# A change to a kernel

A Trainium2 kernel in raw Bass for eight cores. Each change is traced through the code before it is run; then its result is given, and at the end why.

## The inputs

From the reference program:

~~~python
kernel_name = 'mk_decoder_preln_d1_seqx_r2_50cb2d'
~~~

The reference program's inputs, by name, type and shape, before any split over the cores:

~~~text
x: float32 [2, 2048, 512]
ctx_768: float32 [2, 128, 384]
L0_attn_ln1_w: float32 [512]
L0_attn_ln2_w: float32 [512]
L0_attn_time_decay: float32 [512]
L0_attn_time_first: float32 [512]
L0_attn_time_mix_k: float32 [512]
L0_attn_time_mix_v: float32 [512]
L0_attn_time_mix_r: float32 [512]
L0_attn_W_key: float32 [512, 512]
L0_attn_W_value: float32 [512, 512]
L0_attn_W_recept: float32 [512, 512]
L0_attn_W_out: float32 [512, 512]
L0_attn_time_mix_k2: float32 [512]
L0_attn_time_mix_r2: float32 [512]
L0_attn_W_key2: float32 [512, 2048]
L0_attn_W_value2: float32 [2048, 512]
L0_attn_W_recept2: float32 [512, 512]
L0_xattn_Wq: float32 [512, 1024]
L0_xattn_Wk: float32 [384, 1024]
L0_xattn_Wv: float32 [384, 1024]
L0_xattn_Wo: float32 [1024, 512]
L0_xattn_bo: float32 [512]
L0_ffn_w_gate: float32 [2048, 512]
L0_ffn_w_up: float32 [2048, 512]
L0_ffn_w_down: float32 [512, 2048]
~~~

## The kernel

This version passes the check below. Parts that the changes do not touch are left out, as marked.

~~~python
import numpy as np
import concourse.bass as bass
from concourse import mybir
ALU = mybir.AluOpType
ACT = mybir.ActivationFunctionType
F32 = mybir.dt.float32
F32R = mybir.dt.float32r
BF16 = mybir.dt.bfloat16
AX_X = mybir.AxisListType.X
CORES = 8
P = 128
D = 512
KT = D // P
SEQS = 2
SEQ = 2048
PER_SEQ = CORES // SEQS
OWN = SEQ // PER_SEQ
TT = OWN // P
HALO = 2
CH = 512
PRE = (SEQ - OWN) // CH
ROWS = PRE * CH + HALO + OWN
HEADS = 16
# ... lines 24 to 28 left out
PAIRS = HEADS // 2
# ... lines 30 to 33 left out
IT = INNER // P
NI = INNER // D
EPS_LN = 1e-5
EPS_RMS = 1e-6
CLIP = 20.0
E_CLIP = 485165195.40979
E_UNCLIP = 2.061153622438558e-09
MAGIC = 1.5 * 2.0 ** 23
FLOOR = 1e-5
SCALE = DH ** -0.5
N = [CH] * PRE + [HALO + OWN // 2, OWN // 2]
CHUNKS = len(N)
START = [sum(N[:c]) for c in range(CHUNKS)]
TILES = [list(range(KT * c, KT * c + KT)) for c in range(PRE)] + [[12, 13, 14], [15, 16]]
NTILES = 17
FIRST_OWN_TILE = 12
COLUMN = [[P * i for i in range(KT)]] * PRE + [[0, HALO, HALO + P], [0, P]]
OUT_COLUMN = {0: (PRE, 0), 1: (PRE, HALO), 2: (PRE, HALO + P), 3: (PRE + 1, 0), 4: (PRE + 1, P)}
SHARES = [2, 2, 2, 3, 3]
SPLITS = [KT * s for s in SHARES]
# ... lines 54 to 71 left out
def wait(eng, sem, value):
    if value > 0:
        eng.wait_ge(sem, value)
def build_program(nc, t):
# ... lines 76 to 88 left out
    ident = small("ident", [P, P])
# ... lines 90 to 96 left out
    nothing = small("nothing", [P, 1])
# ... lines 98 to 161 left out
    cmx_hi, at = fixed("cm_x_hi", [P, KT, OWN], F32R, at)
    cmx_lo, at = fixed("cm_x_lo", [P, KT, OWN], F32R, at)
    k0 = at
    k_hi, k_lo = [None, None], [None, None]
    for i in range(2):
        k_hi[i], at = fixed(f"cm_k_hi{i}", [P, KT, OWN], F32R, at)
        k_lo[i], at = fixed(f"cm_k_lo{i}", [P, KT, OWN], F32R, at)
    rl, at = fixed("cm_rl", [P, 2, OWN], F32, at)
    cm_hT, mx_at = fixed("cm_hT", [P, KT, OWN + 1], F32, k0)
    cm_mx = [fixed(f"cm_mx{i}", [P, OWN], F32, mx_at + i * OWN * 4)[0] for i in range(3)]
    cm_mx += [fixed(f"cm_mx{i + 3}", [P, OWN], F32, at - 2 * OWN * 4 + i * OWN * 4)[0] for i in range(2)]
    assert mx_at + 3 * OWN * 4 <= k0 + 2 * KT * OWN * 4
    CMX = len(cm_mx)
    kv0 = at
    kb_hi, at = fixed("xa_kb_hi", [P, PAIRS, 2, KEYS], F32R, kv0)
    kb_lo, at = fixed("xa_kb_lo", [P, PAIRS, 2, KEYS], F32R, at)
    vb_hi, at = fixed("xa_vb_hi", [P, PAIRS, 2, P], F32R, at)
    vb_lo, kv_end = fixed("xa_vb_lo", [P, PAIRS, 2, P], F32R, at)
    at = work
    xa_xl, _ = fixed("xa_xl", [P, TT, D], F32, at)
    E, at = fixed("xa_E", [P, SLOTS, GH, KEYS], F32, at)
    xx0 = at
    xa_hi, at = fixed("xa_x_hi", [P, KT, OWN], F32R, xx0)
    xa_lo, at = fixed("xa_x_lo", [P, KT, OWN], F32R, at)
    q_hi, at = fixed("xa_q_hi", [P, PAIRS, OWN], F32R, at)
    q_lo, at = fixed("xa_q_lo", [P, PAIRS, OWN], F32R, at)
# ... lines 188 to 191 left out
    xqT, at = fixed("ff_xqT", [P, KT, OWN], BF16, at)
    S, at = fixed("ff_S", [P, 2, D], F32, at)
# ... lines 194 to 197 left out
    ps = nc.alloc_psum_tensor("ps", [P, 8, D], F32).ap()
# ... lines 199 to 202 left out
    K, V, R, O, KEY0, CK, REC, KEY1, VAL0, KEY2, VAL1, KEY3, VAL2, VAL3, CV, Q0, Q1, O0, O1 = range(19)
    KEY = [KEY0, KEY1, KEY2, KEY3]
    VAL = [VAL0, VAL1, VAL2, VAL3]
    source = {K: cols_panel(t["w_key"], 0), V: cols_panel(t["w_value"], 0), R: cols_panel(t["w_recept"], 0),
              O: cols_panel(t["w_out"], 0), REC: cols_panel(t["w_recept2"], 0),
              Q0: cols_panel(t["w_q"], 0), Q1: cols_panel(t["w_q"], 1),
              O0: rows_panel(t["w_o"], 0), O1: rows_panel(t["w_o"], 1)}
# ... lines 210 to 212 left out
    split_order = [K, V, R, O, KEY0, REC, KEY1, VAL0, KEY2, VAL1, KEY3, VAL2, VAL3, Q0, Q1, O0, O1]
    place_in_order = {n: i for i, n in enumerate(split_order)}
# ... lines 215 to 220 left out
    for i, n in enumerate(split_order[2:5]):
        stream += [("w", n), ("m", i)]
    stream += [("m", i) for i in range(3, MAGS_TM)] + [("w", n) for n in (REC, KEY1, VAL0, KEY2)]
    AFTER_KEY = [[("m", 6)], [("w", VAL1)], [("w", KEY3)], [("w", VAL2)], [("m", 7)], [("w", VAL3)], [("m", 8)],
                 [("m", 9)], [("m", 10)], [("m", 11)], [("w", Q0)], [("w", Q1), ("w", O0)]]
    stream += [e for es in AFTER_KEY for e in es] + [("w", O1)]
    assert len(stream) == len(split_order) + 3 * NI and len(AFTER_KEY) == IT - KT
    stream += [("f", i) for i in range(3 * NI)]
    raw_at = {e: i for i, e in enumerate(stream)}
    FF_AFTER = [CV, Q0, Q1]
# ... lines 231 to 235 left out
    for i, p_at in enumerate((ring0 + ff_slot[2] * SLOT, xx0)):
        p_hi[i], p_at = fixed(f"xa_p_hi{i}", [P, GH, OWN], F32R, p_at)
        p_lo[i], _ = fixed(f"xa_p_lo{i}", [P, GH, OWN], F32R, p_at)
    ctx_k, _ = fixed("xa_ctx_k", [P, CT, HEADS * DH], F32, ring0 + (CK % RING) * SLOT)
    ctx_v, _ = fixed("xa_ctx_v", [P, CT, HEADS * DH], F32, ring0 + (CV % RING) * SLOT)
# ... lines 241 to 255 left out
    mag_done, total_done, mean_done = sem("mag_done"), sem("total_done"), sem("mean_done")
# ... lines 257 to 279 left out
    rec_done, gate_done = sem("rec_done"), sem("gate_done")
    val_done, gv_done, x1_done = sem("val_done"), sem("gv_done"), sem("x1_done")
    kv_zeroed, ctx_done, kv_hi_done, kv_done = sem("kv_zeroed"), sem("ctx_done"), sem("kv_hi_done"), sem("kv_done")
    xa_stats, xa_scales, xa_norm_done = sem("xa_stats"), sem("xa_scales"), sem("xa_norm_done")
    xa_T_done, xa_hi_done, xa_lo_done = sem("xa_T_done"), sem("xa_hi_done"), sem("xa_lo_done")
    q_done, qhi_done, qlo_done = sem("q_done"), sem("qhi_done"), sem("qlo_done")
# ... lines 286 to 289 left out
    ff_stats, ff_scales, ff_norm_done = sem("ff_stats"), sem("ff_scales"), sem("ff_norm_done")
    xscale, xround, xq_done = sem("xscale"), sem("xround"), sem("xq_done")
    xqT_ready, xqT_done = sem("xqT_ready"), sem("xqT_done")
    g_done, u_done, silu_done, prod_done = sem("g_done"), sem("u_done"), sem("silu_done"), sem("prod_done")
    hmag, hfloor, hscale, hround = sem("hmag"), sem("hfloor"), sem("hscale"), sem("hround")
    hq_done, hT_ready, hT2_done = sem("hq_done"), sem("hT_ready"), sem("hT2_done")
# ... lines 296 to 302 stand in the diff
    LNW, DECAY, FIRST, MIXES = 0, 1, 2, 3
    LNW2, MIXES2 = 6, 7
    def bank(i):
        return ps[:, i, :]
    def tm_pT(c, k):
        if c == CHUNKS - 1:
            return ps[:, k // 2, k % 2 * N[c]:(k % 2 + 1) * N[c]]
        return ps[:, (0, 1, 6, 7)[k], 0:N[c]]
    pK = [bank(2), bank(3)]
    pV = ps[:, 4:6, :]
    pR = bank(6)
    pOut = [bank(i) for i in (7, 0, 1, 2, 3)]
    cm_halo = bank(4)
    cm_pT = [bank(i) for i in (5, 0, 1, 7)]
    cm_pK = [bank(4), bank(3)]
    cm_pR = [bank(5), bank(7)]
# ... lines 319 to 325 stand in the diff
    pW = [bank(0), bank(1)]
    xa_out = [bank(i) for i in (4, 3, 2, 7)]
    pG = [bank(0), bank(1)]
    pU = [bank(4), bank(3)]
    ff_pT = [bank(i).bitcast(BF16).rearrange("p (a n) -> p a n", n=P) for i in (5, 6)]
# ... lines 331 to 337 stand in the diff
        return x[:, o:o + n]
    def mx_part(c, n):
        return mx[:, n * N[c]:(n + 1) * N[c]]
    def ek_pair(c, h):
        n, o = N[c], 2 * h * N[c] if c >= PRE else 0
        return ek[:, o:o + 2 * n].rearrange("p (m n) -> p m n", m=2)
# ... lines 344 to 348 left out
    with nc.Block() as block:
        @block.sync
        def _(sp):
            x = t["x"]
            def load_x(c):
                s = c % 2
                wait(sp, T_done, KT * (c - 1))
# ... lines 356 to 398 left out
            sp.wait_ge(*panel_used[CK - RING])
# ... lines 400 to 402 left out
            sp.dma_start(x_own[:, :, :], x[r0:r0 + OWN, :].rearrange("(t p) f -> p t f", p=P)).then_inc(own_in, 16)
# ... lines 404 to 407 left out
            sp.wait_ge(*panel_used[CV - RING])
# ... lines 409 to 416 left out
        def _(pool):
# ... lines 418 to 424 left out
            g.memset(ident[:, :], 0.0).then_inc(ident_done, 1)
            pool.wait_ge(ident_done, 1)
            g.affine_select(out=ident[:, :], in_=ident[:, :], compare_op=ALU.not_equal, fill=1.0,
# ... lines 428 to 430 left out
            g.tensor_copy(identb[:, :], ident[:, :]).then_inc(ident_done, 1)
# ... lines 432 to 434 left out
            def tm_scales(c):
                tl = slice(TILES[c][0], TILES[c][-1] + 1)
# ... lines 437 to 440 left out
                link.mark(g.tensor_scalar(s[4], var, 1.0 + EPS_RMS, EPS_RMS * EPS_LN, ALU.mult, ALU.add))
                link.mark(g.tensor_tensor(s[5], zero[:, 0:n], m, ALU.subtract))
# ... lines 443 to 445 left out
                g.tensor_tensor(s[3], s[2], s[5], ALU.mult).then_inc(scale_done, 1)
                if c >= PRE:
# ... lines 448 to 451 left out
                    link.mark(g.tensor_tensor(s[1], s[5], s[0], ALU.mult))
            def tm_layernorm(c):
                link.settle()
                for i, tile in enumerate(TILES[c]):
                    g.tensor_scalar(xt[:, tile - FIRST_OWN_TILE, :], xi[:, c % 2, i, :], sc[:, 0, tile:tile + 1],
                                    sc[:, 1, tile:tile + 1], ALU.mult, ALU.add).then_inc(xn_done, 1)
# ... lines 458 to 461 left out
            def tm_gated(c, h):
                pair = 2 * (c - PRE) + h
                pool.wait_ge(num_done, pair + 1)
                for m in range(2):
                    pool.wait_ge(recip_y, 2 * pair + m + 1)
                    y = num[c - PRE][:, 2 * h + m, 0:N[c]]
                    g.tensor_tensor(y, y, den[h][:, m, 0:N[c]], ALU.mult).then_inc(y_done, 1)
            def tm_y_low(c, h):
                for m in range(2):
                    k = 2 * h + m
                    pool.wait_ge(yhi_done, KT * (c - PRE) + k + 1)
                    g.tensor_tensor(y_lo[c - PRE][:, k, 0:N[c]], num[c - PRE][:, k, 0:N[c]],
                                    y_hi[c - PRE][:, k, 0:N[c]].bitcast(F32), ALU.subtract).then_inc(ylo_done, 1)
# ... lines 475 to 526 left out
            def quantised(i):
# ... lines 528 to 530 left out
                else:
                    pool.wait_ge(pv_done, PAIRS - 2)
# ... lines 533 to 543 left out
            for u in range(UNITS):
                pool.wait_ge(recip_done, u + 1)
                e = E[:, u % SLOTS, :, :]
                g.tensor_tensor(e, e, sm[:, u % SLOTS, :].unsqueeze(2).broadcast_to([P, GH, KEYS]),
                                ALU.mult).then_inc(prob_done, 1)
# ... lines 549 to 553 left out
            def round_x(tt):
                pool.wait_ge(xround, tt + 1)
                g.tensor_scalar(xq[:, tt, :], ff_xl[:, tt, :], 1.0, -MAGIC, ALU.mult, ALU.add).then_inc(xq_done, 1)
# ... lines 557 to 561 left out
            for tt in range(TT):
# ... lines 563 to 565 left out
                for n in range(2 if tt < TT - 1 else 1):
                    pool.wait_ge(hround, 2 * tt + n + 1)
                    wait(pool, hT_ready, 2 * (tt - 2) + n + 1)
# ... lines 569 to 572 left out
        def _(act):
# ... lines 574 to 577 left out
            s.activation(ew[:, :], ew[:, :], ACT.Exp, scale=-1.0).then_inc(ew_done, 1)
            def weight_high(n):
                i = raw_at[("w", n)]
                act.wait_ge(raw_in[i % RAW], 16 * (i // RAW + 1))
                if n >= RING:
                    act.wait_ge(*panel_used[n - RING])
                s.activation(w_hi[n % RING][:, :, :], raw[i % RAW][:, :, :], ACT.Copy).then_inc(hi_done, 1)
            def tm_normalise(c):
                act.wait_ge(scale_done, c + 1)
                for i, tile in enumerate(TILES[c]):
# ... lines 588 to 591 left out
                    s.activation(xi[:, c % 2, i, :], xi[:, c % 2, i, :], ACT.Identity, bias=sc[:, 3, tile:tile + 1],
                                 scale=sc[:, 2, tile:tile + 1]).then_inc(hp_done, 1)
            def tm_transposed(c):
                n = N[c]
                if c:
                    act.wait_ge(mx_done, SPLIT0[c])
                    s.activation(hT[:, :, 0], hT[:, :, N[c - 1]], ACT.Copy).then_inc(shift_done, 1)
# ... lines 599 to 604 left out
                for k in range(KT):
                    act.wait_ge(T_done, KT * c + k + 1)
                    s.activation(hT[:, k, 1:n + 1], tm_pT(c, k), ACT.Copy,
                                 scale=vec[:, LNW, k:k + 1]).then_inc(hT_done, 1)
                    tm_part(c, k)
            def tm_part(c, n):
                i, k = n // KT, n % KT
                s.activation(mx_part(c, n), tm_pT(c, k), ACT.Copy,
                             scale=gain[:, i, k:k + 1]).then_inc(part_done, 1)
# ... lines 614 to 616 left out
            def tm_highs(c, i):
                done = [k_done, v_done, r_done][i]
                for k in range(KT):
                    n = i * KT + k
                    act.wait_ge(mx_done, SPLIT0[c] + n + 1)
                    if k == 0:
                        if i < 2:
                            wait(act, done, KT * c)
# ... lines 625 to 628 left out
                    s.activation(x_part(x_hi, c, i, k), mx_part(c, n), ACT.Copy).then_inc(xhi_done, 1)
# ... lines 630 to 639 left out
            def tm_receptance(c, m):
                if c >= PRE:
                    act.wait_ge(r_done, KT * (c - PRE) + m + 1)
                    s.activation(er[m // 2][:, m % 2, 0:N[c]], pR[:, 0:N[c]], ACT.Exp,
                                 scale=-1.0).then_inc(er_done, 1)
# ... lines 645 to 649 left out
            def tm_y_high(c, h):
                for m in range(2):
                    k = 2 * h + m
                    act.wait_ge(y_done, KT * (c - PRE) + k + 1)
                    s.activation(y_hi[c - PRE][:, k, 0:N[c]], num[c - PRE][:, k, 0:N[c]], ACT.Copy).then_inc(yhi_done, 1)
            tm_normalise(0)
            weight_high(K)
            tm_transposed(0)
            tm_highs(0, 0)
            weight_high(V)
# ... lines 660 to 664 left out
            for c in range(CHUNKS - 1):
# ... lines 666 to 677 left out
                if not own:
                    weight_high(next(weights))
# ... lines 680 to 710 left out
            weight_high(REC)
            for gi, (a, b) in enumerate(CM_GROUPS):
                act.wait_ge(cm_scales, 4 * (gi + 1))
                for j in range(a, b):
                    s.activation(cm_hp[:, j, :], xt[:, j, :], ACT.Copy,
                                 scale=cm_sc[:, 0, j:j + 1]).then_inc(cm_hp_done, 1)
            def cm_part(n):
                wait(act, cm_xlo_done, n - CMX + 1)
                s.activation(cm_mx[n % CMX][:, :], cm_pT[n % KT], ACT.Copy,
                             scale=gain[:, 3 + n // KT, n % KT:n % KT + 1]).then_inc(cm_part_done, 1)
            def cm_high(n):
                act.wait_ge(cm_mx_done, n + 1)
                dest = cmx_hi if n < KT else k_hi[1]
                s.activation(dest[:, n % KT, :], cm_mx[n % CMX][:, :], ACT.Copy).then_inc(cm_xhi_done, 1)
            for n in range(KT + 2):
                if n < KT:
                    act.wait_ge(cm_T_done, n + 1)
                    s.activation(cm_hT[:, n, 1:OWN + 1], cm_pT[n], ACT.Copy,
                                 scale=vec[:, LNW2, n:n + 1]).then_inc(cm_hT_done, 1)
# ... lines 730 to 734 left out
            def kv_high(part):
                act.wait_ge(kv_zeroed, 2 * part + 2)
                for b in range(2):
                    act.wait_ge(ctx_done, 2 * part + b + 1)
                    for hi, _, src in context_blocks(part, b, ctx_banks[part][b], kb_hi, kb_lo, vb_hi, vb_lo):
                        s.activation(hi, src, ACT.Copy).then_inc(kv_hi_done, 1)
            def cm_k_high(m):
                act.wait_ge(sq_done, m + 1)
                if m == KT:
                    act.wait_ge(rec_done, TT)
                if m >= 2 * KT and m % KT == 0:
                    act.wait_ge(*panel_used[VAL[m // KT - 2]])
                s.activation(k_hi[m // KT % 2][:, m % KT, :], rl[:, m % 2, :], ACT.Copy).then_inc(khi_done, 1)
            for n in range(KT, 2 * KT):
                cm_high(n)
            weight_high(KEY1)
            weight_high(VAL0)
            for m in range(IT):
                cm_k_high(m)
                for kind, n in AFTER_KEY[m - KT] if m >= KT else ():
                    weight_high(n) if kind == "w" else magnitudes(n)
                if m == KT - 1:
                    act.wait_ge(base_done, TT)
                    for tt in range(TT):
                        act.wait_ge(rec_done, tt + 1)
                        s.activation(gate[:, tt, :], cm_pR[tt % 2], ACT.Sigmoid).then_inc(gate_done, 1)
                        if tt == 1:
# ... lines 762 to 780 stand in the diff
                    act.wait_ge(pT_done, u - SLOTS + 1)
                for h in range(GH):
                    ins = s.activation(E[:, u % SLOTS, h, :], pS[u % 4][:, h, :], ACT.Exp,
                                       bias=nm[:, u % SLOTS, h:h + 1], accum_out=sm[:, u % SLOTS, h:h + 1])
                ins.then_inc(exp_done, 1)
            def p_high(u):
                gq, tt = u // TT, u % TT
                act.wait_ge(pT_done, u + 1)
                if u == 0:
                    act.wait_ge(*panel_used[Q1])
                if tt == 0:
                    wait(act, pv_done, 2 * (gq - 1))
                s.activation(p_hi[gq % 2][:, :, tt * P:(tt + 1) * P], pP[u % 2], ACT.Copy).then_inc(phi_done, 1)
            def o_high(i):
                act.wait_ge(pv_done, i + 1)
                s.activation(q_hi[:, i, :], pW[i % 2], ACT.Copy).then_inc(ohi_done, 1)
            def raise_late(i):
                j = raw_at[("f", i)]
                w = raw[j % RAW][:, :, :]
                act.wait_ge(raw_in[j % RAW], 16 * (j // RAW + 1))
# ... lines 801 to 808 stand in the diff
                if u < UNITS:
                    exponentials(u)
                elif u == UNITS:
                    s.activation(nothing[:, :], zero[:, 0:1], ACT.Silu)
                if 0 <= u - LAG < UNITS:
                    p_high(u - LAG)
# ... lines 815 to 818 left out
            def ff_normalise(tt):
                act.wait_ge(ff_scales, 4 * (tt + 1))
                s.activation(ff_xl[:, tt, :], xt[:, 1 + tt, :], ACT.Identity, bias=ln_sc[:, 1, 1, tt:tt + 1],
                             scale=ln_sc[:, 1, 0, tt:tt + 1]).then_inc(ff_norm_done, 1)
            def ff_scale_x(tt):
                act.wait_ge(xscale, XSC * (tt + 1))
                s.activation(ff_xl[:, tt, :], ff_xl[:, tt, :], ACT.Identity, bias=magic[:, :],
                             scale=xs[:, 2, tt:tt + 1]).then_inc(xround, 1)
# ... lines 827 to 833 left out
            def silu(tt, n):
                i = NI * tt + n
                act.wait_ge(g_done, i + 1)
                wait(act, prod_done, i - 1)
                s.activation(S[:, n % 2, :], pG[n % 2], ACT.Silu, scale=xs[:, 3, tt:tt + 1]).then_inc(silu_done, 1)
            def scale_h(tt):
                act.wait_ge(hscale, 4 * (tt + 1))
                for n in range(2 if tt < TT - 1 else 1):
                    hs_ = slice(n * INNER // 2, (n + 1) * INNER // 2)
                    s.activation(G[:, tt % 2, hs_], G[:, tt % 2, hs_], ACT.Identity, bias=magic[:, :],
                                 scale=hs[:, tt % 2, 2:3]).then_inc(hround, 1)
            def take_h(tt):
                for n in range(2 if tt < TT - 1 else 1):
                    act.wait_ge(hT_ready, 2 * tt + n + 1)
                    if n == 0:
                        wait(act, down_done, tt)
                    s.activation(hT2[:, n * IT // 2:(n + 1) * IT // 2, :], pH[n], ACT.Copy).then_inc(hT2_done, 1)
# ... lines 851 to 862 left out
        def _(dve):
# ... lines 864 to 867 left out
            v.tensor_tensor(gain[:, 0:3, :], vec[:, MIXES:MIXES + 3, :],
                            vec[:, LNW:LNW + 1, :].broadcast_to([P, 3, KT]), ALU.mult).then_inc(tables_done, 1)
            v.tensor_tensor(gain[:, 3:5, :], vec[:, MIXES2:MIXES2 + 2, :],
                            vec[:, LNW2:LNW2 + 1, :].broadcast_to([P, 2, KT]), ALU.mult).then_inc(tables_done, 1)
            v.tensor_scalar(rest[:, 0:3, :], vec[:, MIXES:MIXES + 3, :], -1.0, 1.0, ALU.mult,
                            ALU.add).then_inc(tables_done, 1)
            v.tensor_scalar(rest[:, 3:5, :], vec[:, MIXES2:MIXES2 + 2, :], -1.0, 1.0, ALU.mult,
                            ALU.add).then_inc(tables_done, 1)
            stat = Chain(dve, stats)
            def tm_statistics(c):
# ... lines 878 to 885 left out
                for i, tile in enumerate(TILES[c]):
                    stat.mark(v.bn_aggr(mv[:, tile, :], st[:, i, :]))
                assert stat.k == stats_after(c)
            def weight_low(n):
                i = raw_at[("w", n)]
                dve.wait_ge(hi_done, place_in_order[n] + 1)
                v.tensor_tensor(w_lo[n % RING][:, :, :], raw[i % RAW][:, :, :],
                                w_hi[n % RING][:, :, :].bitcast(F32), ALU.subtract).then_inc(lo_done, 1)
            def tm_mix(c, parts):
                wait(dve, shift_done, c)
                for n in parts:
# ... lines 897 to 899 left out
                    v.scalar_tensor_tensor(out=a, in0=hT[:, k, 0:N[c]], scalar=rest[:, i, k:k + 1], in1=a,
                                           op0=ALU.mult, op1=ALU.add).then_inc(mx_done, 1)
            def tm_lows(c, i):
                for n in range(i * KT, i * KT + KT):
                    dve.wait_ge(xhi_done, SPLIT0[c] + n + 1)
                    xh, xl = (x_part(b, c, i, n % KT) for b in (x_hi, x_lo))
                    v.tensor_tensor(xl, mx_part(c, n), xh.bitcast(F32), ALU.subtract).then_inc(xlo_done, 1)
            steps = Chain(dve, wkv)
            def tm_recurrence(c, h):
                n, own = N[c], c >= PRE
                g = KT * c + 2 * h + 2
                ms = slice(2 * h, 2 * h + 2)
# ... lines 912 to 915 left out
                if own:
                    wait(dve, num_done, pairs)
# ... lines 918 to 926 left out
                steps.mark(v.tensor_scalar(e[:, :, 0:HALO], e[:, :, 0:HALO], real[:, c:c + 1], None, ALU.mult))
                dve.wait_ge(v_done, g)
                if own:
                    nu, dn = num[c - PRE][:, ms, 0:n], den[h][:, :, 0:n]
                    steps.settle(1)
                    steps.mark(v.tensor_tensor(nu, et, pV[:, :, 0:n], ALU.mult))
# ... lines 933 to 944 left out
                if own:
                    steps.settle(2)
                    wait(dve, y_done, 2 * (pairs - 1))
# ... lines 948 to 982 left out
            for c in range(CHUNKS):
# ... lines 984 to 999 left out
                if c < PRE:
                    weight_low(next(weights))
# ... lines 1002 to 1015 left out
            weight_low(REC)
            dve.wait_ge(cm_halo_T_done, 1)
            v.tensor_tensor(cm_hT[:, :, 0], cm_halo.rearrange("p (k n) -> p k n", k=KT)[:, :, HALO - 1],
                            vec[:, LNW2, :], ALU.mult).then_inc(cm_shift_done, 1)
            dve.wait_ge(cm_shift_done, 1)
            def cm_low(n):
                dve.wait_ge(cm_xhi_done, n + 1)
                hi, lo = (cmx_hi, cmx_lo) if n < KT else (k_hi[1], k_lo[1])
                v.tensor_tensor(lo[:, n % KT, :], cm_mx[n % CMX][:, :], hi[:, n % KT, :].bitcast(F32),
                                ALU.subtract).then_inc(cm_xlo_done, 1)
            def cm_mix(n):
# ... lines 1027 to 1030 left out
                v.scalar_tensor_tensor(out=a, in0=cm_hT[:, k, 0:OWN], scalar=rest[:, 3 + n // KT, k:k + 1], in1=a,
                                       op0=ALU.mult, op1=ALU.add).then_inc(cm_mx_done, 1)
# ... lines 1033 to 1041 left out
            def kv_low(part):
                for b in range(2):
                    dve.wait_ge(kv_hi_done, 4 * part + 2 * b + 2)
                    for hi, lo, src in context_blocks(part, b, ctx_banks[part][b], kb_hi, kb_lo, vb_hi, vb_lo):
                        v.tensor_tensor(lo, src, hi.bitcast(F32), ALU.subtract).then_inc(kv_done, 1)
            def cm_relu(m):
# ... lines 1048 to 1055 left out
                v.tensor_tensor(r, r, r, ALU.mult).then_inc(sq_done, 1)
            def cm_k_low(m):
                dve.wait_ge(khi_done, m + 1)
                i = m // KT % 2
                v.tensor_tensor(k_lo[i][:, m % KT, :], rl[:, m % 2, :], k_hi[i][:, m % KT, :].bitcast(F32),
                                ALU.subtract).then_inc(klo_done, 1)
            for m in range(IT):
# ... lines 1063 to 1068 left out
                if m == 1:
                    weight_low(KEY1)
                if m == 2:
                    weight_low(VAL0)
                if m == KT:
                    weight_low(KEY2)
                for kind, n in AFTER_KEY[m - 1 - KT] if m > KT else ():
                    if kind == "w":
                        weight_low(n)
# ... lines 1078 to 1081 left out
                if m == KT - 1:
                    kv_low(0)
# ... lines 1084 to 1087 left out
            weight_low(Q1)
            dve.wait_ge(total_done, 3)
            mlink.mark(v.tensor_scalar(mean[:, :, 0], pMean[:, 0:3], 1.0 / (D * INNER), FLOOR, ALU.mult, ALU.max))
            mlink.settle()
            mlink.mark(v.tensor_scalar(mean[:, :, 2], mean[:, :, 0], 1.0 / 127.0, None, ALU.mult))
            v.reciprocal(mean[:, :, 1], mean[:, :, 0]).then_inc(mean_done, 1)
            weight_low(O0)
# ... lines 1095 to 1103 left out
            for tt in range(TT):
                dve.wait_ge(val_done, tt + 1)
                dve.wait_ge(gate_done, tt + 1)
                v.tensor_tensor(cm_acc[tt], gate[:, tt, :], cm_acc[tt], ALU.mult).then_inc(gv_done, 1)
                dve.wait_ge(base_done, tt + 1)
                dve.wait_ge(gv_done, tt + 1)
                v.tensor_tensor(xt[:, 1 + tt, :], xt[:, 1 + tt, :], cm_acc[tt], ALU.add).then_inc(x1_done, 1)
                for a, b in LN_GROUPS:
                    if b == tt + 1:
                        dve.wait_ge(x1_done, b)
                        ln_statistics(0, range(a, b), xa_stat)
            def quantise_up(i):
                j = raw_at[("f", i)]
                w = raw[j % RAW][:, :, :]
                dve.wait_ge(raw_in[j % RAW], 16 * (j // RAW + 1))
                dve.wait_ge(mean_done, 1)
                v.tensor_scalar(w, w, mean[:, i // NI, 1:2], MAGIC, ALU.mult, ALU.add).then_inc(up_done, 1)
            def quantise_clamp(i):
                w = raw[raw_at[("f", i)] % RAW][:, :, :]
                if i < 2 * NI:
                    dve.wait_ge(up_done, i + 1)
# ... lines 1125 to 1141 stand in the diff
                v.reciprocal(sm[:, u % SLOTS, :], sm[:, u % SLOTS, :]).then_inc(recip_done, 1)
            def p_low(u):
                cols = slice(u % TT * P, (u % TT + 1) * P)
                b = u // TT % 2
                dve.wait_ge(phi_done, u + 1)
                v.tensor_tensor(p_lo[b][:, :, cols], pP[u % 2], p_hi[b][:, :, cols].bitcast(F32),
                                ALU.subtract).then_inc(plo_done, 1)
            def o_low(i):
                dve.wait_ge(ohi_done, i + 1)
                v.tensor_tensor(q_lo[:, i, :], pW[i % 2], q_hi[:, i, :].bitcast(F32),
                                ALU.subtract).then_inc(olo_done, 1)
            def maxima(u):
                dve.wait_ge(s_done, u + 1)
                if u >= SLOTS:
# ... lines 1156 to 1165 stand in the diff
            maxima(0)
            for u in range(STEPS + 1):
                if u + 1 < UNITS:
                    maxima(u + 1)
                if 1 <= u <= UNITS:
                    reciprocals(u - 1)
                if 0 <= u - LAG - 1 < UNITS:
                    p_low(u - LAG - 1)
                if u in FFQ_STEPS:
                    quantise_up(FFQ_EARLY + FFQ_STEPS.index(u))
                if u - 1 in FFQ_STEPS:
                    quantise_clamp(FFQ_EARLY + FFQ_STEPS.index(u - 1))
                if u in SPLIT:
                    o_low(SPLIT[u])
                if u - 1 in LATE_STEPS:
                    quantise_clamp(2 * NI + LATE_STEPS.index(u - 1))
# ... lines 1182 to 1189 left out
            def x_scales(tt):
# ... lines 1191 to 1197 left out
                xchain.mark(v.tensor_scalar(a[3], a[0], mean[:, 0, 2:3], None, ALU.mult))
                xchain.mark(v.tensor_scalar(a[4], a[0], mean[:, 1, 2:3], None, ALU.mult))
                xchain.settle(2)
                xchain.mark(v.tensor_scalar(a[2], a[1], 127.0, None, ALU.mult))
# ... lines 1202 to 1208 left out
            quantise_clamp(2 * NI + 2)
# ... lines 1210 to 1212 left out
            quantise_clamp(2 * NI + 3)
            residual(3)
            def product(tt, n):
# ... lines 1216 to 1218 left out
                if n == 0:
                    wait(dve, hq_done, 2 * (tt - 1))
                v.scalar_tensor_tensor(out=G[:, tt % 2, n * D:(n + 1) * D], in0=pU[n % 2],
                                       scalar=xs[:, 4, tt:tt + 1], in1=S[:, n % 2, :],
                                       op0=ALU.mult, op1=ALU.mult).then_inc(prod_done, 1)
# ... lines 1224 to 1227 left out
            def h_scales(tt):
                b = [hs[:, tt % 2, n:n + 1] for n in range(4)]
                dve.wait_ge(hmag, NI * (tt + 1))
                wait(dve, hscale, 4 * tt)
# ... lines 1232 to 1236 left out
                v.tensor_scalar(b[3], b[0], mean[:, 2, 2:3], None, ALU.mult).then_inc(hscale, 1)
                dve.wait_ge(hscale, 4 * tt + 3)
                v.tensor_scalar(b[2], b[1], 127.0, None, ALU.mult).then_inc(hscale, 1)
            half_cols = slice(INNER // 2, INNER)
            def last_half():
# ... lines 1242 to 1244 left out
                v.tensor_scalar(h, h, hs[:, tt % 2, 2:3], MAGIC, ALU.mult, ALU.add).then_inc(last_round, 1)
                dve.wait_ge(last_round, 1)
                dve.wait_ge(hT_ready, 2 * (tt - 1))
                v.tensor_scalar(hq[:, tt % 2, half_cols], h, 1.0, -MAGIC, ALU.mult, ALU.add).then_inc(last_hq, 1)
# ... lines 1249 to 1252 left out
            def mlp_residual(tt):
                dve.wait_ge(down_done, tt + 1)
                r = xt[:, 1 + tt, :]
                v.scalar_tensor_tensor(out=r, in0=pD, scalar=hs[:, tt % 2, 3:4], in1=r,
                                       op0=ALU.mult, op1=ALU.add).then_inc(y2_done, 1)
# ... lines 1258 to 1279 left out
        def _(pe):
            mm = nc.tensor.matmul
            transpose = nc.tensor.transpose
            pe.wait_ge(ident_done, 3)
            def tm_transposes(c):
                tiles = TILES[c]
                pe.wait_ge(hp_done, tiles[-1] + 1)
                wait(pe, part_done, SPLIT0[c])
                if c == CHUNKS - 1:
                    pe.wait_ge(hT_done, KT * c)
                for k in range(KT):
                    for i, tile in enumerate(tiles):
# ... lines 1292 to 1295 left out
            def tm_project(c, m, i, out, signal):
                cols = slice(m * P, (m + 1) * P)
# ... lines 1298 to 1308 left out
            def tm_keys(c, m):
# ... lines 1310 to 1312 left out
                wait(pe, ek_done, g - 1)
                wait(pe, ekt_done, g - KT * PRE - 1)
# ... lines 1315 to 1323 left out
            def tm_receptance(c, m):
# ... lines 1325 to 1327 left out
                wait(pe, er_done, KT * (c - PRE) + m)
# ... lines 1329 to 1369 left out
            def context(part, b):
                if part == 0:
                    for i in range(4):
                        m = 4 * b + i
                        for k in range(CT):
                            ins = mm(ctx_banks[0][b][:, i * KEYS:(i + 1) * KEYS],
                                     ctx_k[:, k, m * P:(m + 1) * P], cT[:, k, :], start=k == 0, stop=k == CT - 1)
                else:
                    for k in range(CT):
                        ins = mm(ctx_banks[1][b], cT[:, k, :], ctx_v[:, k, b * D:(b + 1) * D], start=k == 0,
                                 stop=k == CT - 1)
                ins.then_inc(ctx_done, 1)
# ... lines 1382 to 1386 left out
            context(0, 0)
# ... lines 1388 to 1390 left out
            def cm_transposes(a, b):
                pe.wait_ge(cm_hp_done, b)
                for k in range(KT):
                    for j in range(max(a, 1), b):
                        ins = transpose(cm_pT[k][:, (j - 1) * P:j * P], cm_hp[:, j, k * P:(k + 1) * P], ident[:, :])
# ... lines 1396 to 1399 left out
            for k in range(KT):
                ins = transpose(cm_halo[:, k * P:(k + 1) * P], cm_hp[:, 0, k * P:(k + 1) * P], ident[:, :])
# ... lines 1402 to 1406 left out
            context(0, 1)
            def cm_key_hi(wh, wl, m, k):
                cols = slice(m % KT * P, (m % KT + 1) * P)
                for w in (wh, wl):
                    mm(cm_pK[m % 2], w[:, k, cols], cmx_hi[:, k, :], start=k == 0 and w is wh, stop=False)
            def cm_key_lo(wh, m, k):
                cols = slice(m % KT * P, (m % KT + 1) * P)
                return mm(cm_pK[m % 2], wh[:, k, cols], cmx_lo[:, k, :], start=False, stop=k == KT - 1)
# ... lines 1415 to 1428 left out
            def cm_keys(n, first=0):
                pe.wait_ge(lo_done, place_in_order[KEY[n]] + 1)
                wh, wl = w_hi[KEY[n] % RING], w_lo[KEY[n] % RING]
                for m in range(KT * n + first, KT * n + KT):
                    wait(pe, relu_done, m - 1)
# ... lines 1434 to 1438 left out
            def cm_receptance():
                pe.wait_ge(lo_done, place_in_order[REC] + 1)
                pe.wait_ge(cm_xlo_done, 2 * KT)
                pe.wait_ge(cm_part_done, 2 * KT)
                wh, wl = w_hi[REC % RING], w_lo[REC % RING]
                for tt in range(TT):
                    wait(pe, gate_done, tt - 1)
                    i = 0
                    cols = slice(tt * P, (tt + 1) * P)
                    for k in range(KT):
                        for a, w in ((k_hi[1], wh), (k_lo[1], wh), (k_hi[1], wl)):
                            ins = mm(cm_pR[tt % 2], a[:, k, cols], w[:, k, :], start=i == 0, stop=i == 3 * KT - 1)
                            i += 1
                    ins.then_inc(rec_done, 1)
            def cm_values(n):
# ... lines 1454 to 1459 left out
                for tt in range(TT):
                    if n == 3 and tt == 2:
                        pe.wait_ge(consts_done, 1)
                        pe.wait_ge(sums_done, 3)
                        for i in range(3):
                            mm(pMean[:, i:i + 1], ones[:, :], sums[:, i, 4:5], start=True,
                               stop=True).then_inc(total_done, 1)
                    cols = slice(tt * P, (tt + 1) * P)
                    for k in range(KT):
# ... lines 1469 to 1471 left out
                        for i, (a, w) in enumerate(((kh, wh), (kl, wh), (kh, wl))):
                            ins = mm(cm_acc[tt], a[:, k, cols], w[:, k, :], start=m == 0 and i == 0,
# ... lines 1474 to 1479 left out
            cm_keys(0, 2)
            cm_receptance()
            cm_keys(1)
            cm_values(0)
            cm_keys(2)
            cm_values(1)
# ... lines 1486 to 1534 stand in the diff
                    for n, (q, kb) in enumerate(((q_hi, kb_hi), (q_lo, kb_hi), (q_hi, kb_lo))):
                        ins = mm(pS[u % 4][:, 2 * p:2 * p + 2, :], q[:, i, cols], kb[:, i, :, :],
                                 start=n == 0, stop=n == 2)
                ins.then_inc(s_done, 1)
            def probabilities(u):
                pe.wait_ge(prob_done, u + 1)
                wait(pe, plo_done, u - 1)
                for h in range(GH):
                    ins = transpose(pP[u % 2][:, h, :], E[:, u % SLOTS, h, :], ident[:, :])
                ins.then_inc(pT_done, 1)
            def weighted(i):
                gq, p = i // 2, i % 2
                pe.wait_ge(plo_done, TT * (gq + 1))
                wait(pe, olo_done, i - 1)
                n = 0
                for h in range(2):
                    for vb, pr in ((vb_hi, p_hi), (vb_lo, p_hi), (vb_hi, p_lo)):
                        ins = mm(pW[p], vb[:, i, h, :], pr[gq % 2][:, 2 * p + h, :], start=n == 0, stop=n == 5)
                        n += 1
                ins.then_inc(pv_done, 1)
            def output(tt, pairs):
                cols = slice(tt * P, (tt + 1) * P)
                for i in pairs:
                    pe.wait_ge(olo_done, i + 1)
                    w = O0 if i < KT else O1
                    wh, wl = w_hi[w % RING], w_lo[w % RING]
                    for n, (a, ww) in enumerate(((q_hi, wh), (q_lo, wh), (q_hi, wl))):
                        ins = mm(xa_out[tt], a[:, i, cols], ww[:, i % KT, :], start=i == 0 and n == 0,
# ... lines 1563 to 1570 stand in the diff
            for u in range(STEPS):
                if 0 <= u - LAG < UNITS:
                    probabilities(u - LAG)
                if u + 2 < UNITS:
                    scores(u + 2)
                if u in WEIGHTED:
                    weighted(WEIGHTED[u])
                if u == UNITS + LAG - 1:
                    pe.wait_ge(lo_done, place_in_order[O1] + 1)
# ... lines 1580 to 1583 left out
            output(0, range(PAIRS - 2, PAIRS))
            output(1, range(PAIRS - 2, PAIRS))
            output(2, range(PAIRS))
            def transpose_x(tt):
                pe.wait_ge(xq_done, tt + 1)
                pe.wait_ge(plo_done, UNITS)
                wait(pe, xqT_done, tt - 1)
# ... lines 1591 to 1595 left out
            def gate_up(tt, n):
                if n == 0:
                    pe.wait_ge(xqT_done, tt + 1)
                if tt == 0 and n == 0:
                    pe.wait_ge(quant_done, 2 * NI)
                    pe.wait_ge(olo_done, PAIRS)
                    pe.wait_ge(x2_done, 2)
                i = NI * tt + n
                cols, ns = slice(tt * P, (tt + 1) * P), slice(n * D, (n + 1) * D)
                wait(pe, silu_done, i - 1)
                for k in range(KT):
                    ins = mm(pG[n % 2], xqT[:, k, cols], wg[:, k, ns], start=k == 0, stop=k == KT - 1)
                ins.then_inc(g_done, 1)
                wait(pe, prod_done, i - 1)
                for k in range(KT):
                    ins = mm(pU[n % 2], xqT[:, k, cols], wu[:, k, ns], start=k == 0, stop=k == KT - 1)
                ins.then_inc(u_done, 1)
            def transpose_h(tt):
                for n in range(2):
# ... lines 1615 to 1619 left out
                    wait(pe, hT2_done, 2 * tt + n - 1)
# ... lines 1621 to 1624 left out
            def down(tt):
                wait(pe, y2_done, tt)
                pe.wait_ge(x2_done, 3)
                pe.wait_ge(quant_done, 3 * NI)
                for k in range(IT):
# ... lines 1630 to 1633 left out
                    ins = mm(pD, hT2[:, k, :], wd[:, k, :], start=k == 0, stop=k == IT - 1)
                ins.then_inc(down_done, 1)
            transpose_x(0)
            output(3, range(PAIRS))
# ... lines 1638 to 1650 left out
def context_blocks(part, b, bank, kb_hi, kb_lo, vb_hi, vb_lo):
    blocks = []
    pairs = slice(4 * b, 4 * b + 4)
    for h in range(2):
        rows = slice(h * DH, (h + 1) * DH)
        if part == 0:
            src = bank[rows, :].rearrange("p (m n) -> p m n", n=KEYS)
            blocks.append((kb_hi[rows, pairs, h, :], kb_lo[rows, pairs, h, :], src))
        else:
            src = bank.rearrange("p (m n) -> p m n", n=P)[:, :, rows]
# ... lines 1661 to 1665 left out
WEIGHTED = {TT * (i // 2 + 1) + LAG + 1 + i % 2: i for i in range(PAIRS)}
SPLIT = {u + (2 if i < PAIRS - 2 else 1): i for u, i in WEIGHTED.items()}
# ... lines 1668 to 1675 left out
def kernel(**inputs):
# ... lines 1677 to 1702 left out
    context = np.asarray(inputs["ctx_768"])
    in_maps = []
    for core in range(CORES):
# ... lines 1706 to 1721 left out
~~~

## The check

Each version is built for the chip and then run in the instruction-level simulator with its race detector on. The run must end, and the outputs must be finite and agree with the reference within bounds. A version can fail by a data race, a semaphore race, a deadlock, NaN or inf, wrong values, a read of memory that it has not written, or a refusal by the build. The simulator fills memory that was never written with NaN and refuses most reads of bytes that still belong to an earlier tile. The race detector takes semaphore waits and drains, with what follows from them, as order. Queue order serves between TensorE's matmuls and transposes, except in the row-tile case below; on another engine it does not order a compute instruction's write after an earlier compute instruction's read, whatever the distance. It also counts as data races, when nothing orders them, two engines on one PSUM bank and 32-partition quadrant, reads included; two matmuls from different row tiles of one tiling mode into one bank and quadrant; and two Pool instructions in which different Q7 cores both read or both write the same 16 partitions, the cores being counted from each operand's start partition. A wait on an engine's compute instruction covers its earlier compute instructions. Most reads of SBUF or PSUM bytes last written under another tensor's name are refused, padding included.

## Change 1, to the kernel above

~~~diff
--- before.py
+++ after.py
@@ -296,7 +296,7 @@
     down_done, y2_done = sem("down_done"), sem("y2_done")
     last_round, last_hq, last_hT = sem("last_round"), sem("last_hq"), sem("last_hT")
     panel_used = {K: (k_done, KT * CHUNKS), V: (v_done, KT * CHUNKS), R: (r_done, 2 * KT), O: (out_done, OUTS),
-                  CK: (ctx_done, 2), REC: (rec_done, TT), CV: (ctx_done, 4), Q0: (q_done, KT), Q1: (q_done, PAIRS)}
+                  CK: (ctx_done, 2), REC: (rec_done, TT), CV: (ctx_done, 4), Q0: (q_done, PAIRS + KT), Q1: (q_done, 2 * PAIRS)}
     for n in range(4):
         panel_used[KEY[n]] = (key_done, KT * (n + 1))
         panel_used[VAL[n]] = (part_val_done, n + 1) if n < 3 else (val_done, TT)
@@ -319,7 +319,7 @@
     cm_acc = [bank(i) for i in (0, 1, 2, 7)]
     ctx_banks = [[bank(6), bank(2)], [bank(5), bank(6)]]
     pMean = bank(6)
-    xa_pT = [bank(i) for i in (4, 3, 0, 1)]
+    xa_pT = [[ps[:, i, n * P * TT // 2:(n + 1) * P * TT // 2] for i in pair for n in range(2)] for pair in ((4, 3), (0, 1))]
     pQ = [bank(2), bank(7)]
     pS = [bank(i).rearrange("p (h n) -> p h n", h=GH) for i in (4, 3, 2, 7)]
     pP = [bank(i).rearrange("p (h n) -> p h n", h=GH) for i in (5, 6)]
@@ -331,7 +331,8 @@
     pH = [bank(i).bitcast(BF16).rearrange("p (a n) -> p a n", n=P) for i in (5, 6)]
     pD = bank(2)
     CM_GROUPS = [(0, 3), (3, 4), (4, 5)]
-    LN_GROUPS = [(0, 3), (3, 4)]
+    LN_GROUPS = [(0, 2), (2, 4)]
+    HALF = OWN // 2
     def x_part(x, c, i, k):
         n = N[c]
         o = [k * n, KT * CH + k * n, (KT + k) * n if k < KT - 1 else KT * CH + KT * n][i]
@@ -762,19 +763,21 @@
                             kv_high(0)
                     weight_high(KEY2)
             s.activation(nothing[:, :], zero[:, 0:1], ACT.Exp)
-            for gi, (a, b) in enumerate(LN_GROUPS):
-                act.wait_ge(xa_scales, 4 * (gi + 1))
-                for tt in range(a, b):
+            def xa_normalise(half_):
+                act.wait_ge(xa_scales, 4 * (half_ + 1))
+                for tt in range(*LN_GROUPS[half_]):
                     s.activation(xa_xl[:, tt, :], xt[:, 1 + tt, :], ACT.Identity, bias=ln_sc[:, 0, 1, tt:tt + 1],
                                  scale=ln_sc[:, 0, 0, tt:tt + 1]).then_inc(xa_norm_done, 1)
-            for k in range(KT):
-                act.wait_ge(xa_T_done, k + 1)
-                s.activation(xa_hi[:, k, :], xa_pT[k], ACT.Copy).then_inc(xa_hi_done, 1)
-            weight_high(O1)
-            kv_high(1)
-            def q_high(i):
-                act.wait_ge(q_done, i + 1)
-                s.activation(q_hi[:, i, :], pQ[i % 2], ACT.Copy, scale=SCALE).then_inc(qhi_done, 1)
+            def xa_high(half_):
+                for k in range(KT):
+                    act.wait_ge(xa_T_done, KT * half_ + k + 1)
+                    s.activation(xa_hi[:, k, half_ * HALF:(half_ + 1) * HALF], xa_pT[half_][k],
+                                 ACT.Copy).then_inc(xa_hi_done, 1)
+            def q_high(half_, i):
+                j = PAIRS * half_ + i
+                act.wait_ge(q_done, j + 1)
+                s.activation(q_hi[:, i, half_ * HALF:(half_ + 1) * HALF], pQ[j % 2][:, 0:HALF], ACT.Copy,
+                             scale=SCALE).then_inc(qhi_done, 1)
             def exponentials(u):
                 act.wait_ge(max_done, u + 1)
                 if u >= SLOTS:
@@ -801,8 +804,19 @@
                 act.wait_ge(mean_done, 1)
                 s.activation(w, w, ACT.Identity, bias=magic[:, :],
                              scale=mean[:, i // NI, 1:2]).then_inc(late_up, 1)
+            xa_normalise(0)
+            xa_high(0)
+            xa_normalise(1)
+            q_high(0, 0)
+            q_high(0, 1)
+            xa_high(1)
+            q_high(0, 2)
+            weight_high(O1)
+            kv_high(1)
+            for i in range(3, PAIRS):
+                q_high(0, i)
             for i in range(PAIRS):
-                q_high(i)
+                q_high(1, i)
             for u in range(STEPS + 1):
                 if u in SPLIT and u < STEPS - 2:
                     o_high(SPLIT[u])
@@ -1125,17 +1139,18 @@
                 else:
                     dve.wait_ge(late_up, i - 2 * NI + 1)
                 v.tensor_scalar(w, w, MAGIC - 1.0, MAGIC + 1.0, ALU.max, ALU.min).then_inc(clamp_done, 1)
-            quantise_up(0)
-            quantise_clamp(0)
-            for k in range(KT):
-                dve.wait_ge(xa_hi_done, k + 1)
-                v.tensor_tensor(xa_lo[:, k, :], xa_pT[k], xa_hi[:, k, :].bitcast(F32),
-                                ALU.subtract).then_inc(xa_lo_done, 1)
-            weight_low(O1)
-            def q_low(i):
-                dve.wait_ge(qhi_done, i + 1)
-                v.scalar_tensor_tensor(out=q_lo[:, i, :], in0=pQ[i % 2], scalar=SCALE,
-                                       in1=q_hi[:, i, :].bitcast(F32), op0=ALU.mult,
+            def xa_low(half_):
+                cols = slice(half_ * HALF, (half_ + 1) * HALF)
+                for k in range(KT):
+                    dve.wait_ge(xa_hi_done, KT * half_ + k + 1)
+                    v.tensor_tensor(xa_lo[:, k, cols], xa_pT[half_][k], xa_hi[:, k, cols].bitcast(F32),
+                                    ALU.subtract).then_inc(xa_lo_done, 1)
+            def q_low(half_, i):
+                cols = slice(half_ * HALF, (half_ + 1) * HALF)
+                j = PAIRS * half_ + i
+                dve.wait_ge(qhi_done, j + 1)
+                v.scalar_tensor_tensor(out=q_lo[:, i, cols], in0=pQ[j % 2][:, 0:HALF], scalar=SCALE,
+                                       in1=q_hi[:, i, cols].bitcast(F32), op0=ALU.mult,
                                        op1=ALU.subtract).then_inc(qlo_done, 1)
             def reciprocals(u):
                 dve.wait_ge(exp_done, u + 1)
@@ -1156,10 +1171,20 @@
                     dve.wait_ge(exp_done, u - SLOTS + 1)
                 v.tensor_reduce(nm[:, u % SLOTS, :], pS[u % 4], AX_X, ALU.max, negate=True).then_inc(max_done, 1)
             mlink.settle()
+            xa_low(0)
+            q_low(0, 0)
+            q_low(0, 1)
+            xa_low(1)
+            q_low(0, 2)
+            quantise_up(0)
+            weight_low(O1)
+            quantise_clamp(0)
+            for i in range(3, PAIRS):
+                q_low(0, i)
+                if i == 3:
+                    kv_low(1)
             for i in range(PAIRS):
-                q_low(i)
-                if i == 0:
-                    kv_low(1)
+                q_low(1, i)
                 if i in FFQ_QUERIES:
                     quantise_up(FFQ_QUERIES.index(i) + 1)
                     quantise_clamp(FFQ_QUERIES.index(i) + 1)
@@ -1486,49 +1511,49 @@
             cm_keys(3)
             cm_values(2)
             cm_values(3)
-            def xa_transposes(a, b):
+            def xa_transposes(half_):
+                a, b = LN_GROUPS[half_]
                 pe.wait_ge(xa_norm_done, b)
                 for k in range(KT):
                     for tt in range(a, b):
-                        ins = transpose(xa_pT[k][:, tt * P:(tt + 1) * P], xa_xl[:, tt, k * P:(k + 1) * P], ident[:, :])
-                    if b == TT:
-                        ins.then_inc(xa_T_done, 1)
+                        ins = transpose(xa_pT[half_][k][:, (tt - a) * P:(tt - a + 1) * P],
+                                        xa_xl[:, tt, k * P:(k + 1) * P], ident[:, :])
+                    ins.then_inc(xa_T_done, 1)
             pe.wait_ge(cv_in, 16)
-            for b in range(2):
-                if b:
-                    pe.wait_ge(mean_done, 1)
-                context(1, b)
+            context(1, 0)
             pe.wait_ge(relu_done, IT)
-            pe.wait_ge(x1_done, 2)
-            for a, b in LN_GROUPS:
-                xa_transposes(a, b)
-            def queries(i):
+            xa_transposes(0)
+            pe.wait_ge(mean_done, 1)
+            context(1, 1)
+            def queries(half_, i):
+                j = PAIRS * half_ + i
                 q = Q0 if i < KT else Q1
                 wh, wl = w_hi[q % RING], w_lo[q % RING]
                 if i % KT == 0:
                     pe.wait_ge(lo_done, place_in_order[q] + 1)
-                if i < 2:
+                if j < 2:
                     pe.wait_ge(x1_done, TT)
-                wait(pe, qlo_done, i - 1)
+                wait(pe, qlo_done, j - 1)
+                tokens = slice(half_ * HALF, (half_ + 1) * HALF)
                 cols = slice(i % KT * P, (i % KT + 1) * P)
                 n = 0
                 for k in range(KT):
                     if i == 0:
-                        pe.wait_ge(xa_lo_done, k + 1)
+                        pe.wait_ge(xa_lo_done, KT * half_ + k + 1)
                     for w, a in ((wh, xa_hi), (wl, xa_hi), (wh, xa_lo)):
-                        ins = mm(pQ[i % 2], w[:, k, cols], a[:, k, :], start=n == 0, stop=n == 3 * KT - 1)
+                        ins = mm(pQ[j % 2][:, 0:HALF], w[:, k, cols], a[:, k, tokens], start=n == 0, stop=n == 3 * KT - 1)
                         n += 1
                 ins.then_inc(q_done, 1)
             def scores(u):
                 gq, tt = u // TT, u % TT
                 if tt == 0:
-                    pe.wait_ge(qlo_done, 2 * gq + 2)
+                    pe.wait_ge(qlo_done, PAIRS + 2 * gq + 2)
                 if u == 0:
                     pe.wait_ge(kv_done, 8)
-                    pe.wait_ge(xa_lo_done, KT)
+                    pe.wait_ge(xa_lo_done, 2 * KT)
                 wait(pe, exp_done, u - 3)
                 if u in (2, 3):
-                    pe.wait_ge(qlo_done, PAIRS + u - 3)
+                    pe.wait_ge(qlo_done, 2 * PAIRS + u - 3)
                 cols = slice(tt * P, (tt + 1) * P)
                 for p in range(2):
                     i = 2 * gq + p
@@ -1563,8 +1588,14 @@
                                  stop=i == PAIRS - 1 and n == 2)
                 if PAIRS - 1 in pairs:
                     ins.then_inc(xo_done, 1)
+            queries(0, 0)
+            queries(0, 1)
+            pe.wait_ge(x1_done, 2)
+            xa_transposes(1)
+            for i in range(2, PAIRS):
+                queries(0, i)
             for i in range(PAIRS):
-                queries(i)
+                queries(1, i)
             scores(0)
             scores(1)
             some = range(PAIRS - 2)
~~~

### Trace

1. Hunks in order.
- `panel_used`: Q0 becomes `(q_done, PAIRS + KT)` = 12, Q1 becomes `(q_done, 2 * PAIRS)` = 16.
- `xa_pT`: from four whole banks 4, 3, 0, 1 to two lists of four half-bank slices. Pair (4,3) serves half 0 and pair (0,1) serves half 1.
- `LN_GROUPS` becomes (0,2),(2,4). `HALF = OWN // 2` is new.
- ScalarE: `xa_normalise`, `xa_high` and `q_high` take a half, and the order of calls is new. Semaphores are `xa_norm_done`, `xa_hi_done`, `qhi_done`.
- VectorE: `xa_low` and `q_low` take a half. `quantise_up(0)`, `quantise_clamp(0)`, `weight_low(O1)` and `kv_low(1)` move.
- TensorE: `xa_transposes(half_)` increments `xa_T_done` on every k. The contexts are moved around it, `queries` runs 16 times on 256 columns, and the `scores` waits are raised. The two halves are called in a new order.

2. Shapes. SEQ 2048 over PER_SEQ 4 gives OWN = 512, TT = 4, HALF = 256. `P * TT // 2` is also 256. In the comprehension n is the inner loop, so `xa_pT[0]` is bank 4 [0:256], bank 4 [256:512], bank 3 [0:256], bank 3 [256:512]. Each 128-column transpose lands at (tt-a)*P = 0 or 128, inside the 256 columns. `a[:, k, tokens]` and `pQ[j % 2][:, 0:HALF]` are both 256 wide. Operands are legal: TensorE writes PSUM, while ScalarE and VectorE read it with one PSUM input each.

3. Counts. `xa_T_done` rises 4 per half; `xa_high(0)` waits 1..4 and `xa_high(1)` waits 5..8. `xa_hi_done` and `xa_lo_done` reach 8, which matches `2 * KT` in `scores`. `q_done` runs to 16. With j = 8*half + i, the last use of Q0 is half 1, i = 3, j = 11, count 12, equal to PAIRS + KT. Q1 ends at 16. `scores` at u = 0 waits `qlo_done` 10, covering j = 8 and 9. At u = 2 it waits 15, which covers j = 14, the last in bank 2. At u = 3 it waits 16, which covers j = 15 in bank 7. These agree.

4. Does the new order deadlock? TensorE: context(1,0), transposes 0 (needs `xa_norm_done` 2), `mean_done`, context(1,1), queries j = 0, 1, transposes 1 (needs `xa_norm_done` 4), then queries j = 2 on. ScalarE: normalise 0, high 0, normalise 1, q_high j = 0, 1, high 1, q_high 2, O1, kv_high(1). VectorE: low 0, q_low 0, 1, low 1, q_low 2, then `weight_low(O1)`. Query j = 2 waits `qlo_done` 1, query j = 3 waits 2. Every wait has its producer ahead. `mean_done` and `x1_done` are produced before `xa_low(0)` on VectorE. `kv_high(1)` needs `ctx_done` 4, from context(1,1), already ahead of query 0 on TensorE. Could `weight_high(O1)` be waiting for the raised Q0 count? RING is not printed, but the earlier code called `weight_high(O1)` before any `q_high`. A wait for four queries would have stopped it, since query 2 needs `qlo_done` 1. So O1's predecessor is not Q0 or Q1. No cycle is seen in the printed lines.

5. Reuse of banks across phases. Banks 4 and 3 were `cm_pK`; `pe.wait_ge(relu_done, IT)` stands before `xa_transposes(0)`. Banks 0 and 1 were `cm_acc[0]` and `[1]`, and `pe.wait_ge(x1_done, 2)` stands before `xa_transposes(1)`. Bank 6 is `pMean`, read by VectorE before `mean_done`, and context(1,1) comes after that wait. `pQ` banks 2 and 7 were `cm_acc[2]` and `[3]`, guarded by `x1_done` TT for j < 2. All of these close.

6. Bank sharing inside one half. The old `xa_pT[k]` gave each k its own bank; the new one puts k = 0 and k = 1 in bank 4. What separates TensorE's writes for k = 1 from ScalarE's read for k = 0? TensorE runs `for k in range(KT)`: transposes tt = 0, 1 into bank 4 [0:256], then `ins.then_inc(xa_T_done, 1)`, giving 1. It goes straight on to tt = 0, 1 into bank 4 [256:512], with no wait between. ScalarE in `xa_high(0)` does `act.wait_ge(xa_T_done, KT * half_ + k + 1)`, which is 1 for k = 0, and reads `xa_pT[0][0]`, bank 4, all partitions. The k = 1 transposes and that read are therefore unordered: the read does not need count 2, and TensorE waits for no `xa_hi_done`. The Trainium skill's PSUM page says a matmul write against a ScalarE read in one bank and quadrant collides even at disjoint columns. The columns being disjoint does not help. The same holds at k = 2 and 3 in bank 3, and in half 1 at counts 5 and 7 in banks 0 and 1.

7. A second pair: ScalarE against VectorE. `xa_high(0)` at k = 1 reads bank 4 [256:512] after `xa_T_done` 2. `xa_low(0)` at k = 0 waits `xa_hi_done` 1 and reads bank 4 [0:256]. ScalarE's k = 1 copy waits for nothing from VectorE, and VectorE's k = 0 wait does not cover that copy. Two reads of one bank on two engines are unordered. The check counts reads against reads. VectorE at k = 0 is also unordered with TensorE's k = 1 transposes, since `xa_hi_done` 1 carries only `xa_T_done` 1.

8. Does a neighbouring wait repair either? Within `xa_transposes` the only wait is `xa_norm_done`, before the loop. Within `xa_high` and `xa_low` the only waits are the two quoted. By contrast `kv_low` waits `4 * part + 2 * b + 2`, both ScalarE reads of its bank. Nothing like it stands here.

9. Remaining places. `pQ` alternates banks by j; low j follows high j, and query j+2 waits `qlo_done` j+1, so that is ordered. `xa_hi` for half 0 is now written when only two residual tiles are surely done; whether `gate` overlaps that region is decided by left-out lines, so nothing is claimed. `ln_sc` and `xa_scales` still get two groups, and the scale code is not printed.

10. Weighing. Deadlock, counts and shapes close. The bank 4 sharing of step 6 is present on every schedule, because the order is missing from the waits themselves, and it is met at the first transposes of half 0. Step 7 is a second instance. The forecast is that the race detector reports a PSUM bank conflict between TensorE's k = 1 transposes and ScalarE's copy of k = 0.

Verdict before the run: it fails with a data race (chance of passing: 4 in 100).

### Result

The version failed with a data race.

~~~text
PsumBankConflict: PSUM bank conflict (core 0): Activation READ(ps) and the earlier PE WRITE(ps) both use PSUM bank 4, partitions 0-31, and nothing orders them: the earlier instruction is PE instruction #1190 and engine Activation is only synchronized with PE instructions through #1188.
Prior Instruction I-3986 :  PE Matmult out=[dt.float32@ps_set+2432:[[4096, 128], [1, 128]]] in=[dt.float32@ident_49_set:[[128, 128], [1, 128]], dt.float32@xa_xl_131_set+640:[[2048, 128], [1, 128]]] start_tensor_calc=True stop_tensor_calc=True is_transpose=True tile_size=(128, 128) tile_position=(0, 0)  update:S[xa_T_done]++1
Current Instruction I-1055 : ACT Activation wait:S[xa_T_done]>=1 out=[dt.float32r@xa_x_hi_133_set:[[2048, 128], [1, 256]]] in=[dt.float32@ps_set+2048:[[4096, 128], [1, 256]], 0, 1, 0] func=ActivationFunctionType.Copy  update:S[xa_hi_done]++1
~~~

## Trying a fix

Steps 6 and 7 found it. PE #1190 writes `ps_set+2432`, which is 2048 + 256 + 128, tile 1 of k = 1 in bank 4; Activation waits for `xa_T_done` 1, through #1188, and reads `ps_set+2048`. Both readers must wait for their bank's second count, in both halves.

~~~diff
--- before.py
+++ after.py
@@ -771,5 +771,5 @@
             def xa_high(half_):
                 for k in range(KT):
-                    act.wait_ge(xa_T_done, KT * half_ + k + 1)
+                    act.wait_ge(xa_T_done, KT * half_ + k // 2 * 2 + 2)
                     s.activation(xa_hi[:, k, half_ * HALF:(half_ + 1) * HALF], xa_pT[half_][k],
                                  ACT.Copy).then_inc(xa_hi_done, 1)
@@ -1143,5 +1143,5 @@
                 cols = slice(half_ * HALF, (half_ + 1) * HALF)
                 for k in range(KT):
-                    dve.wait_ge(xa_hi_done, KT * half_ + k + 1)
+                    dve.wait_ge(xa_hi_done, KT * half_ + k // 2 * 2 + 2)
                     v.tensor_tensor(xa_lo[:, k, cols], xa_pT[half_][k], xa_hi[:, k, cols].bitcast(F32),
                                     ALU.subtract).then_inc(xa_lo_done, 1)
~~~

The waits become 2, 2, 4, 4 and then 6, 6, 8, 8, so each bank passes whole from TensorE to ScalarE and from ScalarE to VectorE. No new cycle arises: the k loops of `xa_transposes` and `xa_high` wait for nothing behind them. The totals stay at 8. The remaining risk is the one of step 9: `xa_hi` is written earlier than before, and left-out placements such as that of `gate` could conflict with it. Chance of passing: 80 in 100.

The patched version passed the check.

The run confirms that the raised waits clear the reported pair and that no second fault shows in the simulator; it was not run on a chip. No run tested either hunk alone, so the need for the VectorE wait rests on step 7. The patch cures the fault. It gives up only the overlap of one slice's copy or subtraction with the next slice's access in the same bank; both token halves and the bank layout stay.

## Why change 1 failed

The deciding rule is in the message and in the PSUM page of the Trainium skill: two engines on one bank and quadrant need an order, even at disjoint columns. Before the change each k had a bank of its own, complete at its signal, so the count for one slice also closed its bank. By the same page an actual overlap on a chip raises `PSUM_COLLISION`, status 1004, with mostly wrong read data (not run).

The trace in hindsight. Step 6 decided it, and the message names its pair; steps 6 and 7 hold. The second fault, in step 7 (ScalarE's k = 1 read against VectorE's k = 0 read), follows from the code but was not reported; the patched version orders it too. Step 4 inferred O1's ring predecessor without RING printed, from the earlier call order. Step 9 left the `gate` overlap and the scale code open on omitted lines; the patched version passed with the same halves, so the simulator found nothing there.

To carry over. When per-slice PSUM outputs are packed into fewer banks while each slice is still signalled separately, check that no reader released by one slice's count can meet the writer, or a reader on another engine, at any other slice in the same bank and quadrant.
